# DLRM tower: seventh one-hot table, two-part float32r table split on VectorE, four-slot one-hot ring, gather groups of four

A Trainium2 kernel in raw Bass, reviewed for correctness before it was run.

## The reference

~~~python
import numpy as np
import jax
import jax.numpy as jnp
def _softmax(x, axis=-1):
    return jax.nn.softmax(x, axis=axis)
def _gelu(x):
    return jax.nn.gelu(x, approximate=True)
def _silu(x):
    return jax.nn.silu(x)
def _sigmoid(x):
    return jax.nn.sigmoid(x)
def _layernorm(x, axis=-1, eps=1e-05):
    m = jnp.mean(x, axis=axis, keepdims=True)
    v = jnp.var(x, axis=axis, keepdims=True)
    return (x - m) / jnp.sqrt(v + eps)
def _scatter_add(tgt, idx, src, axis=0):
    return tgt.at[idx].add(src)
def _segment_sum(src, seg, n):
    return jax.ops.segment_sum(src, seg, n)
kernel_name = 'mk_dlrm_tower_d1_rec_r8_ae0b7b'
def setup_inputs(seed: int=0):
    np.random.seed(seed)
    _w = jnp.asarray
    def _rec_inputs():
        import jax
        import jax.numpy as jnp
        _tk = jax.random.key(seed)
        dense_ctx = jax.random.normal(jax.random.fold_in(_tk, 190), (2048, 16), jnp.float32)
        ids = jnp.stack([jax.random.randint(jax.random.fold_in(_tk, 200 + f), (2048,), 0, v, jnp.int32) for f, v in enumerate([1250, 1000, 1250, 1250, 1000, 125000, 1000, 1250, 1000, 1250, 1250, 1250, 1000, 1250, 1250, 12500, 12500, 1000, 1250, 1250, 1250, 1250, 1250, 12500, 12500, 12500, 1250])], axis=1)
        tbl_0 = 0.05 * jax.random.normal(jax.random.fold_in(_tk, 500 + 0), (1250, 128), jnp.float32)
        tbl_1 = 0.05 * jax.random.normal(jax.random.fold_in(_tk, 500 + 1), (1000, 128), jnp.float32)
        tbl_2 = 0.05 * jax.random.normal(jax.random.fold_in(_tk, 500 + 2), (1250, 128), jnp.float32)
        tbl_3 = 0.05 * jax.random.normal(jax.random.fold_in(_tk, 500 + 3), (1250, 128), jnp.float32)
        tbl_4 = 0.05 * jax.random.normal(jax.random.fold_in(_tk, 500 + 4), (1000, 128), jnp.float32)
        tbl_5 = 0.05 * jax.random.normal(jax.random.fold_in(_tk, 500 + 5), (125000, 128), jnp.float32)
        tbl_6 = 0.05 * jax.random.normal(jax.random.fold_in(_tk, 500 + 6), (1000, 128), jnp.float32)
        tbl_7 = 0.05 * jax.random.normal(jax.random.fold_in(_tk, 500 + 7), (1250, 128), jnp.float32)
        tbl_8 = 0.05 * jax.random.normal(jax.random.fold_in(_tk, 500 + 8), (1000, 128), jnp.float32)
        tbl_9 = 0.05 * jax.random.normal(jax.random.fold_in(_tk, 500 + 9), (1250, 128), jnp.float32)
        tbl_10 = 0.05 * jax.random.normal(jax.random.fold_in(_tk, 500 + 10), (1250, 128), jnp.float32)
        tbl_11 = 0.05 * jax.random.normal(jax.random.fold_in(_tk, 500 + 11), (1250, 128), jnp.float32)
        tbl_12 = 0.05 * jax.random.normal(jax.random.fold_in(_tk, 500 + 12), (1000, 128), jnp.float32)
        tbl_13 = 0.05 * jax.random.normal(jax.random.fold_in(_tk, 500 + 13), (1250, 128), jnp.float32)
        tbl_14 = 0.05 * jax.random.normal(jax.random.fold_in(_tk, 500 + 14), (1250, 128), jnp.float32)
        tbl_15 = 0.05 * jax.random.normal(jax.random.fold_in(_tk, 500 + 15), (12500, 128), jnp.float32)
        tbl_16 = 0.05 * jax.random.normal(jax.random.fold_in(_tk, 500 + 16), (12500, 128), jnp.float32)
        tbl_17 = 0.05 * jax.random.normal(jax.random.fold_in(_tk, 500 + 17), (1000, 128), jnp.float32)
        tbl_18 = 0.05 * jax.random.normal(jax.random.fold_in(_tk, 500 + 18), (1250, 128), jnp.float32)
        tbl_19 = 0.05 * jax.random.normal(jax.random.fold_in(_tk, 500 + 19), (1250, 128), jnp.float32)
        tbl_20 = 0.05 * jax.random.normal(jax.random.fold_in(_tk, 500 + 20), (1250, 128), jnp.float32)
        tbl_21 = 0.05 * jax.random.normal(jax.random.fold_in(_tk, 500 + 21), (1250, 128), jnp.float32)
        tbl_22 = 0.05 * jax.random.normal(jax.random.fold_in(_tk, 500 + 22), (1250, 128), jnp.float32)
        tbl_23 = 0.05 * jax.random.normal(jax.random.fold_in(_tk, 500 + 23), (12500, 128), jnp.float32)
        tbl_24 = 0.05 * jax.random.normal(jax.random.fold_in(_tk, 500 + 24), (12500, 128), jnp.float32)
        tbl_25 = 0.05 * jax.random.normal(jax.random.fold_in(_tk, 500 + 25), (12500, 128), jnp.float32)
        tbl_26 = 0.05 * jax.random.normal(jax.random.fold_in(_tk, 500 + 26), (1250, 128), jnp.float32)
        _rk = jax.random.fold_in(_tk, 7)
        W_top1 = 0.0521996 * jax.random.normal(jax.random.fold_in(_tk, 801), (367, 512), jnp.float32)
        W_top2 = 0.0441942 * jax.random.normal(jax.random.fold_in(_tk, 802), (512, 256), jnp.float32)
        W_top3 = 0.0625 * jax.random.normal(jax.random.fold_in(_tk, 803), (256, 1), jnp.float32)
        b_top1 = jnp.zeros((512,), jnp.float32)
        b_top2 = jnp.zeros((256,), jnp.float32)
        return (dense_ctx, ids, tbl_0, tbl_1, tbl_2, tbl_3, tbl_4, tbl_5, tbl_6, tbl_7, tbl_8, tbl_9, tbl_10, tbl_11, tbl_12, tbl_13, tbl_14, tbl_15, tbl_16, tbl_17, tbl_18, tbl_19, tbl_20, tbl_21, tbl_22, tbl_23, tbl_24, tbl_25, tbl_26, W_top1, b_top1, W_top2, b_top2, W_top3)
    dense_ctx, ids, tbl_0, tbl_1, tbl_2, tbl_3, tbl_4, tbl_5, tbl_6, tbl_7, tbl_8, tbl_9, tbl_10, tbl_11, tbl_12, tbl_13, tbl_14, tbl_15, tbl_16, tbl_17, tbl_18, tbl_19, tbl_20, tbl_21, tbl_22, tbl_23, tbl_24, tbl_25, tbl_26, W_top1, b_top1, W_top2, b_top2, W_top3 = _rec_inputs()
    def _L0_rec_setup():
        import jax, jax.numpy as jnp
        import numpy as np
        NUM_FEATURES = 27
        EMBED_DIM = 128
        BATCH = 4096
        key = jax.random.key(seed)
        inputs = jax.random.normal(key, (BATCH, NUM_FEATURES, EMBED_DIM), dtype=jnp.float32)
        return {'inputs': inputs}
    _L0_rec_all = _L0_rec_setup()
    _L0_rec_in = {k: v for k, v in _L0_rec_all.items() if k in ()}
    del _L0_rec_all
    return {'dense_ctx': dense_ctx, 'ids': ids, 'tbl_0': tbl_0, 'tbl_1': tbl_1, 'tbl_2': tbl_2, 'tbl_3': tbl_3, 'tbl_4': tbl_4, 'tbl_5': tbl_5, 'tbl_6': tbl_6, 'tbl_7': tbl_7, 'tbl_8': tbl_8, 'tbl_9': tbl_9, 'tbl_10': tbl_10, 'tbl_11': tbl_11, 'tbl_12': tbl_12, 'tbl_13': tbl_13, 'tbl_14': tbl_14, 'tbl_15': tbl_15, 'tbl_16': tbl_16, 'tbl_17': tbl_17, 'tbl_18': tbl_18, 'tbl_19': tbl_19, 'tbl_20': tbl_20, 'tbl_21': tbl_21, 'tbl_22': tbl_22, 'tbl_23': tbl_23, 'tbl_24': tbl_24, 'tbl_25': tbl_25, 'tbl_26': tbl_26, 'W_top1': W_top1, 'b_top1': b_top1, 'W_top2': W_top2, 'b_top2': b_top2, 'W_top3': W_top3}
def reference(dense_ctx, ids, tbl_0, tbl_1, tbl_2, tbl_3, tbl_4, tbl_5, tbl_6, tbl_7, tbl_8, tbl_9, tbl_10, tbl_11, tbl_12, tbl_13, tbl_14, tbl_15, tbl_16, tbl_17, tbl_18, tbl_19, tbl_20, tbl_21, tbl_22, tbl_23, tbl_24, tbl_25, tbl_26, W_top1, b_top1, W_top2, b_top2, W_top3):
    import jax
    import jax.numpy as jnp
    def _L0_rec_ref(inputs):
        import jax, jax.numpy as jnp
        import numpy as np
        NUM_FEATURES = 27
        EMBED_DIM = 128
        BATCH = 4096
        interactions = jnp.einsum('bnd,bmd->bnm', inputs, inputs)
        n = inputs.shape[1]
        i, j = jnp.triu_indices(n, k=1)
        return interactions[:, i, j]
    e = jnp.stack([tbl_0[ids[:, 0]], tbl_1[ids[:, 1]], tbl_2[ids[:, 2]], tbl_3[ids[:, 3]], tbl_4[ids[:, 4]], tbl_5[ids[:, 5]], tbl_6[ids[:, 6]], tbl_7[ids[:, 7]], tbl_8[ids[:, 8]], tbl_9[ids[:, 9]], tbl_10[ids[:, 10]], tbl_11[ids[:, 11]], tbl_12[ids[:, 12]], tbl_13[ids[:, 13]], tbl_14[ids[:, 14]], tbl_15[ids[:, 15]], tbl_16[ids[:, 16]], tbl_17[ids[:, 17]], tbl_18[ids[:, 18]], tbl_19[ids[:, 19]], tbl_20[ids[:, 20]], tbl_21[ids[:, 21]], tbl_22[ids[:, 22]], tbl_23[ids[:, 23]], tbl_24[ids[:, 24]], tbl_25[ids[:, 25]], tbl_26[ids[:, 26]]], axis=1)
    z = _L0_rec_ref(e)
    z = z.reshape(z.shape[0], -1)
    h = jnp.concatenate([z, dense_ctx], axis=1)
    h = jnp.maximum(h @ W_top1 + b_top1, 0.0)
    h = jnp.maximum(h @ W_top2 + b_top2, 0.0)
    y = h @ W_top3
    return y
_drawn_inputs = setup_inputs
def setup_inputs(seed=0):
    import zlib
    import numpy as np
    out = dict(_drawn_inputs(seed))
    spreads = {'b_top1': (0.0, 0.1), 'b_top2': (0.0, 0.1)}
    factors = {}
    for name, (base, spread) in spreads.items():
        noise = np.random.default_rng([zlib.crc32(name.encode()), seed]).standard_normal(out[name].shape)
        drawn = base * np.exp(spread * noise) if base else spread * noise
        out[name] = jnp.asarray(drawn.astype(out[name].dtype))
    for name, factor in factors.items():
        out[name] = (out[name] * factor).astype(out[name].dtype)
    return out
~~~

## The kernel before

This version passed the check below.

~~~python
import numpy as np
import concourse.bass as bass
from concourse import mybir
from contextlib import ExitStack
P = 128
BATCH, NF, D, ND = 2048, 27, 128, 16
ROWS = [1250, 1000, 1250, 1250, 1000, 125000, 1000, 1250, 1000, 1250, 1250, 1250, 1000, 1250, 1250,
        12500, 12500, 1000, 1250, 1250, 1250, 1250, 1250, 12500, 12500, 12500, 1250]
H1, H2 = 512, 256
NOH = 6
ONEHOT = sorted(range(NF), key=lambda f: ROWS[f])[:NOH]
GATHER = [f for f in range(NF) if f not in ONEHOT]
ORDER = GATHER + ONEHOT
NG = len(GATHER)
KR = 125
KT = [ROWS[f] // KR for f in ONEHOT]
PARTS = 3
PAIR = 2 * P
NPAIR = BATCH // PAIR
FG = 3
TG = NG // FG
GATHERED = 16 * FG
FP = 32
GS = P // 4
GB = 4
NGB = GS // GB
HALF = (NF - 1) // 2
NZ = NF * HALF
ZROW = NF + HALF
NIN = NZ + ND
KC = -(-NIN // P)
LAST = NIN - (KC - 1) * P
def first_layer_rows():
    i, j = np.triu_indices(NF, k=1)
    number = {(int(a), int(b)): n for n, (a, b) in enumerate(zip(i, j))}
    rows = []
    for a in range(NF):
        for k in range(1, HALF + 1):
            x, y = ORDER[a], ORDER[(a + k) % NF]
            rows.append(number[min(x, y), max(x, y)])
    return rows + list(range(NZ, NIN))
def wait(eng, sem, value):
    if not isinstance(value, int) or value > 0:
        eng.wait_ge(sem, value)
def dlrm_tower(nc, ids, ids_t, dense, tables, w1, b1, w2, b2, w3, out):
    fp32, bf16, fp16, i32 = mybir.dt.float32, mybir.dt.bfloat16, mybir.dt.float16, mybir.dt.int32
    ALU, ACT = mybir.AluOpType, mybir.ActivationFunctionType
    ctx = ExitStack()
    with ctx:
        def sb(name, shape, dt):
            return ctx.enter_context(nc.sbuf_tensor(name, shape, dt))
        def sem(name):
            return ctx.enter_context(nc.semaphore(name))
        rows = [sb(f"rows{s}", [P, NG, D], fp32) for s in range(2)]
        emb = sb("emb", [P, 2 * P * FP], fp32)
        emb_g = emb[:, :].rearrange("p (s g q f) -> p s g q f", s=2, g=GS, q=4)
        emb_w = emb[:, :].rearrange("p (s g q f) -> p s f q g", s=2, g=GS, q=4)
        raw = [sb(f"raw{s}", [KR, max(KT), D], fp32) for s in range(2)]
        tab = [sb(f"tab{f}", [KR, PARTS, KT[f], D], bf16) for f in range(NOH)]
        onehot = [sb(f"onehot{f}", [KR, KT[f], PAIR], bf16) for f in range(NOH)]
        idx = [sb(f"idx{s}", [P, NF], i32) for s in range(2)]
        idb = sb("idb", [KR, NOH, PAIR], i32)
        idh = sb("idh", [KR, NOH, PAIR], fp16)
        rown_i = sb("rown_i", [KR, sum(sorted(set(KT)))], i32)
        rown = sb("rown", [KR, sum(sorted(set(KT)))], fp32)
        ident = sb("ident", [P, P], fp32)
        gram = [sb(f"gram{s}", [P, GS, NF], fp32) for s in range(2)]
        zrow = sb("zrow", [P, NF, ZROW], fp32)
        zin = [sb(f"zin{s}", [P, KC * P], fp32) for s in range(2)]
        h0 = sb("h0", [P, KC, PAIR], fp32)
        h1 = sb("h1", [P, H1 // P, PAIR], fp32)
        h2 = sb("h2", [P, H2 // P, PAIR], fp32)
        ysb = sb("ysb", [1, BATCH], fp32)
        w1s = sb("w1s", [P, KC, H1], fp32)
        w2s = sb("w2s", [P, H1 // P, H2], fp32)
        w3s = sb("w3s", [P, H2 // P], fp32)
        b1s = sb("b1s", [P, H1 // P], fp32)
        b2s = sb("b2s", [P, H2 // P], fp32)
        def bank(name):
            return ctx.enter_context(nc.psum_tensor(name, [P, 512], fp32))
        tb = [bank(f"tb{i}") for i in range(2)]
        gb = [bank(f"gb{i}") for i in range(2)]
        xb = [bank(f"xb{i}") for i in range(2)]
        mb = [bank(f"mb{i}") for i in range(2)]
        s_ident = sem("identity_built")
        s_rowi = sem("row_numbers_built")
        s_rown = sem("row_numbers_cast")
        s_zero = sem("pads_zeroed")
        s_idx = [sem(f"ids_loaded{s}") for s in range(2)]
        s_idb = sem("onehot_ids_loaded")
        s_idh = sem("onehot_ids_cast")
        s_free = sem("rows_free")
        s_oh = sem("onehot_made")
        s_raw = [sem(f"table_loaded{s}") for s in range(2)]
        s_hi = sem("table_high")
        s_rest = sem("table_rest")
        s_mid = sem("table_mid")
        s_tab = sem("table_split")
        s_wts = sem("weights_loaded")
        s_rows = [[sem(f"gathered{s}_{g}") for g in range(TG)] for s in range(2)]
        s_t, s_tf = sem("transposed"), sem("transposed_copied")
        s_g = sem("gram_done")
        s_gf = [sem(f"gram_copied{i}") for i in range(2)]
        s_x = [sem(f"x_done{i}") for i in range(2)]
        s_xf = [sem(f"x_copied{i}") for i in range(2)]
        s_m, s_mf = sem("layer_done"), sem("layer_copied")
        s_zt, s_zd, s_z = sem("products_turned"), sem("products_repeated"), sem("inputs_packed")
        s_dense = [sem(f"dense_loaded{s}") for s in range(2)]
        s_out = sem("out_stored")
        X = [0, 0, 1, 0, 1, 0]
        def x_onehot(p, f):
            return p * 4 + [1, 2, 1, 3, 2, 4][f]
        def x1_inputs(p, s):
            return p * 4 + 3 + s
        tcol = {t: sum(x for x in sorted(set(KT)) if x < t) for t in set(KT)}
        block = ctx.enter_context(nc.Block())
        @block.sync
        def _(sp):
            def load_ids(p, s):
                sp.dma_start(idx[s][:, :], ids[bass.ds((p * 2 + s) * P, P), :]).then_inc(s_idx[s], 16)
            def load_onehot_ids(p):
                src = ids_t[:, bass.ds(p * PAIR, PAIR)].rearrange("(o f) b -> o f b", o=1).to_broadcast([KR, NOH, PAIR])
                sp.dma_start(idb[:, :, :], src).then_inc(s_idb, 16)
            def load_dense(p, s):
                wait(sp, s_x[1], x1_inputs(p - 1, s))
                sp.dma_start(zin[s][:, NZ:NIN], dense[bass.ds((p * 2 + s) * P, P), :]).then_inc(s_dense[s], 16)
            def step(p, last):
                load_dense(p, 0)
                if not last:
                    sp.wait_ge(s_idh, p + 1)
                    load_onehot_ids(p + 1)
                    for g in range(TG):
                        sp.wait_ge(s_rows[0][g], (p + 1) * GATHERED)
                    load_ids(p + 1, 0)
                load_dense(p, 1)
                if not last:
                    for g in range(TG):
                        sp.wait_ge(s_rows[1][g], (p + 1) * GATHERED)
                    load_ids(p + 1, 1)
            load_ids(0, 0)
            load_ids(0, 1)
            load_onehot_ids(0)
            for f in range(NOH):
                if f >= 2:
                    sp.wait_ge(s_tab, f - 1)
                src = tables[ONEHOT[f]].rearrange("(p t) d -> p t d", t=KT[f])
                sp.dma_start(raw[f % 2][:, 0:KT[f], :], src).then_inc(s_raw[f % 2], 16)
            sp.dma_start(w1s[:, 0:KC - 1, :], w1[0:(KC - 1) * P, :].rearrange("(c p) n -> p c n", p=P)).then_inc(s_wts, 16)
            sp.dma_start(w1s[0:LAST, KC - 1, :], w1[(KC - 1) * P:NIN, :]).then_inc(s_wts, 16)
            sp.dma_start(w2s[:, :, :], w2.rearrange("(c p) n -> p c n", p=P)).then_inc(s_wts, 16)
            sp.dma_start(w3s[:, :], w3).then_inc(s_wts, 16)
            sp.dma_start(b1s[:, :], b1).then_inc(s_wts, 16)
            sp.dma_start(b2s[:, :], b2).then_inc(s_wts, 16)
            step(0, False)
            with sp.Fori(1, NPAIR - 1) as p:
                step(p, False)
            step(NPAIR - 1, True)
            sp.wait_ge(s_mf, 4 * NPAIR)
            sp.dma_start(out.rearrange("b o -> o b"), ysb[:, :]).then_inc(s_out, 16)
            sp.wait_ge(s_out, 16)
        @block.gpsimd
        def _(pool):
            def gather(p, s):
                pool.wait_ge(s_idx[s], p * 16 + 16)
                for g in range(TG):
                    wait(pool, s_t, (p - 1) * 2 * TG + s * TG + g + 1)
                    pool.sem_inc(s_free, 1)
                    for j in range(FG * g, FG * g + FG):
                        f = GATHER[j]
                        pool.indirect_dma_start(
                            out=rows[s][:, j, :], out_offset=None, in_=tables[f][:, :],
                            in_offset=bass.IndirectOffsetOnAxis(ap=idx[s][:, f:f + 1], axis=0),
                        ).then_inc(s_rows[s][g], 16)
            for t in sorted(set(KT)):
                pool.iota(rown_i[:, tcol[t]:tcol[t] + t], pattern=[[1, t]], base=0, channel_multiplier=t).then_inc(s_rowi, 1)
            pool.memset(ident[:, :], 0.0).then_inc(s_ident, 1)
            pool.wait_ge(s_ident, 1)
            pool.affine_select(out=ident[:, :], in_=ident[:, :], compare_op=ALU.not_equal, fill=1.0, base=0,
                               pattern=[[-1, P]], channel_multiplier=1).then_inc(s_ident, 1)
            for s in range(2):
                gather(0, s)
            with pool.Fori(1, NPAIR) as p:
                for s in range(2):
                    gather(p, s)
        @block.vector
        def _(dve):
            def make_onehot(p, f):
                if f == 0:
                    dve.wait_ge(s_idh, p + 1)
                wait(dve, s_x[X[f]], x_onehot(p - 1, f))
                for t in range(KT[f]):
                    ins = dve.tensor_scalar(onehot[f][:, t, :], idh[:, f, :],
                                            rown[:, tcol[KT[f]] + t:tcol[KT[f]] + t + 1], None, ALU.is_equal)
                ins.then_inc(s_oh, 1)
            def copy_gram(p, s, k):
                dve.wait_ge(s_g, p * 16 + s * NGB + k + 1)
                if k == 1:
                    wait(dve, s_zt, (p - 1) * 2 + s + 1)
                for q in range(4):
                    ins = dve.tensor_copy(
                        gram[s][32 * q:32 * q + 32, GB * k:GB * k + GB, :],
                        gb[1][32 * q:32 * q + 32, 0:GB * 4 * NF].rearrange("p (g c) -> p g c", g=GB)[:, :, NF * q:NF * q + NF])
                ins.then_inc(s_gf[1], 1)
            def pack_inputs(p, s):
                n = p * 2 + s
                dve.wait_ge(s_gf[0], p * 8 + 4 * s + 4)
                dve.wait_ge(s_gf[1], p * 8 + 4 * s + 4)
                wait(dve, s_z, n)
                dve.transpose(zrow[:, :, 0:FP], gram[s][:, :, :].rearrange("p g f -> p f g")).then_inc(s_zt, 1)
                dve.wait_ge(s_zt, n + 1)
                dve.tensor_copy(zrow[:, HALF + 1:NF, NF:ZROW], zrow[:, HALF + 1:NF, 0:HALF]).then_inc(s_zd, 1)
                dve.wait_ge(s_zd, n + 1)
                wait(dve, s_x[1], x1_inputs(p - 1, s))
                flat = zrow[:, :, :].rearrange("p a c -> p (a c)")
                diagonal = bass.AP(tensor=flat.tensor, offset=flat.offset + 1,
                                   ap=[list(flat.ap[0]), [ZROW + 1, NF], [1, HALF]])
                dve.tensor_copy(zin[s][:, 0:NZ].rearrange("p (a k) -> p a k", a=NF), diagonal).then_inc(s_z, 1)
            def step(p, last):
                if not last:
                    for f in range(NOH):
                        make_onehot(p + 1, f)
                for s in range(2):
                    for k in range(1, NGB, 2):
                        copy_gram(p, s, k)
                    pack_inputs(p, s)
            for s in range(2):
                dve.memset(zin[s][:, NIN:KC * P], 0.0)
            dve.memset(emb[:, :].rearrange("p (b f) -> p b f", f=FP)[:, :, NF:FP], 0.0).then_inc(s_zero, 1)
            dve.wait_ge(s_rowi, len(set(KT)))
            dve.tensor_copy(rown[:, :], rown_i[:, :]).then_inc(s_rown, 1)
            dve.wait_ge(s_rown, 1)
            for f in range(NOH):
                make_onehot(0, f)
                w = raw[f % 2][:, 0:KT[f], :]
                dve.wait_ge(s_hi, f + 1)
                dve.tensor_tensor(w, w, tab[f][:, 0, :, :], ALU.subtract).then_inc(s_rest, 1)
                dve.wait_ge(s_mid, f + 1)
                dve.tensor_tensor(tab[f][:, 2, :, :], w, tab[f][:, 1, :, :], ALU.subtract).then_inc(s_tab, 1)
            step(0, False)
            with dve.Fori(1, NPAIR - 1) as p:
                step(p, False)
            step(NPAIR - 1, True)
        @block.scalar
        def _(act):
            def cast_ids(p):
                act.wait_ge(s_idb, p * 16 + 16)
                wait(act, s_oh, p * NOH)
                act.activation(idh[:, :, :], idb[:, :, :], ACT.Copy).then_inc(s_idh, 1)
            def copy_onehot(p, f):
                act.wait_ge(s_x[X[f]], x_onehot(p, f))
                if f == 0:
                    wait(act, s_g, p * 16)
                act.activation(emb_w[:, :, NG + f, :, :], xb[X[f]][:, 0:PAIR].rearrange("p (s q g) -> p s q g", s=2, q=4),
                               ACT.Copy).then_inc(s_xf[X[f]], 1)
            def copy_transposed(p, s, g):
                act.wait_ge(s_t, p * 2 * TG + s * TG + g + 1)
                act.activation(emb_w[:, s, FG * g:FG * g + FG, :, :],
                               tb[(s * TG + g) % 2][:, 0:FG * P].rearrange("p (f q b) -> p f q b", f=FG, q=4), ACT.Copy).then_inc(s_tf, 1)
            def copy_gram(p, s, k):
                act.wait_ge(s_g, p * 16 + s * NGB + k + 1)
                if k == 0:
                    wait(act, s_zt, (p - 1) * 2 + s + 1)
                for q in range(4):
                    ins = act.activation(
                        gram[s][32 * q:32 * q + 32, GB * k:GB * k + GB, :],
                        gb[0][32 * q:32 * q + 32, 0:GB * 4 * NF].rearrange("p (g c) -> p g c", g=GB)[:, :, NF * q:NF * q + NF],
                        ACT.Copy)
                ins.then_inc(s_gf[0], 1)
            def copy_inputs(p, s):
                act.wait_ge(s_x[1], x1_inputs(p, s))
                if s == 0:
                    wait(act, s_m, p * 4 - 2)
                act.activation(h0[:, :, s * P:s * P + P], xb[1][:, 0:KC * P].rearrange("p (c b) -> p c b", c=KC),
                               ACT.Copy).then_inc(s_xf[1], 1)
            def copy_layer(p, u):
                act.wait_ge(s_m, p * 4 + u + 1)
                if u < 2:
                    for c in range(2):
                        ins = act.activation(h1[:, 2 * u + c, :], mb[u][:, c * PAIR:c * PAIR + PAIR], ACT.Relu,
                                             bias=b1s[:, 2 * u + c:2 * u + c + 1])
                elif u == 2:
                    for c in range(2):
                        ins = act.activation(h2[:, c, :], mb[0][:, c * PAIR:c * PAIR + PAIR], ACT.Relu, bias=b2s[:, c:c + 1])
                else:
                    ins = act.activation(ysb[:, bass.ds(p * PAIR, PAIR)], mb[1][0:1, 0:PAIR], ACT.Copy)
                ins.then_inc(s_mf, 1)
            def step(p, first, last):
                copy_onehot(p, 0)
                if not last:
                    cast_ids(p + 1)
                copy_transposed(p, 0, 0)
                copy_transposed(p, 0, 1)
                copy_onehot(p, 1)
                if not first:
                    copy_inputs(p - 1, 1)
                copy_transposed(p, 0, 2)
                copy_transposed(p, 0, 3)
                copy_onehot(p, 2)
                if not first:
                    copy_layer(p - 1, 0)
                    copy_layer(p - 1, 1)
                copy_onehot(p, 3)
                if not first:
                    copy_layer(p - 1, 2)
                copy_transposed(p, 0, 4)
                copy_onehot(p, 4)
                if not first:
                    copy_layer(p - 1, 3)
                copy_transposed(p, 0, 5)
                copy_transposed(p, 0, 6)
                copy_onehot(p, 5)
                copy_transposed(p, 1, 0)
                copy_transposed(p, 1, 1)
                for k in range(0, NGB - 2, 2):
                    copy_gram(p, 0, k)
                    copy_transposed(p, 1, 2 + k // 2)
                copy_gram(p, 0, NGB - 2)
                copy_transposed(p, 1, 5)
                copy_transposed(p, 1, 6)
                for k in range(0, NGB, 2):
                    copy_gram(p, 1, k)
                    if k == NGB // 2:
                        copy_inputs(p, 0)
            cast_ids(0)
            for f in range(NOH):
                w = raw[f % 2][:, 0:KT[f], :]
                act.wait_ge(s_raw[f % 2], 16 * (f // 2 + 1))
                act.activation(tab[f][:, 0, :, :], w, ACT.Copy).then_inc(s_hi, 1)
                act.wait_ge(s_rest, f + 1)
                act.activation(tab[f][:, 1, :, :], w, ACT.Copy).then_inc(s_mid, 1)
            act.wait_ge(s_zero, 1)
            step(0, True, False)
            with act.Fori(1, NPAIR - 1) as p:
                step(p, False, False)
            step(NPAIR - 1, False, True)
            copy_inputs(NPAIR - 1, 1)
            for u in range(4):
                copy_layer(NPAIR - 1, u)
        @block.tensor
        def _(pe):
            def lookup(p, f, first=False):
                pe.wait_ge(s_oh, p * NOH + f + 1)
                if first:
                    pe.wait_ge(s_tab, f + 1)
                wait(pe, s_xf[X[f]], x_onehot(p, f) - 1)
                n = KT[f] * PARTS
                for i in range(n):
                    t, part = divmod(i, PARTS)
                    ins = pe.matmul(xb[X[f]][:, 0:PAIR], tab[f][:, part, t, :], onehot[f][:, t, :],
                                    start=(i == 0), stop=(i == n - 1))
                ins.then_inc(s_x[X[f]], 1)
            def transpose_rows(p, s, g):
                pe.wait_ge(s_rows[s][g], (p + 1) * GATHERED)
                wait(pe, s_tf, p * 2 * TG + s * TG + g - 1)
                for j in range(FG):
                    ins = pe.transpose(tb[(s * TG + g) % 2][:, j * P:j * P + P], rows[s][:, FG * g + j, :], ident[:, :])
                ins.then_inc(s_t, 1)
            def gram_products(p, s, k):
                if k == 0:
                    pe.wait_ge(s_tf, p * 2 * TG + s * TG + TG)
                    pe.wait_ge(s_xf[0], x_onehot(p, NOH - 1))
                    pe.wait_ge(s_xf[1], x_onehot(p, NOH - 2))
                wait(pe, s_gf[k % 2], p * 8 + 4 * s + k // 2)
                for j in range(GB):
                    x = emb_g[:, s, GB * k + j, :, :]
                    ins = pe.matmul(gb[k % 2][:, j * 4 * NF:(j + 1) * 4 * NF], x.rearrange("p q f -> p (q f)"), x[:, :, 0:NF],
                                    start=True, stop=True)
                ins.then_inc(s_g, 1)
            def transpose_inputs(p, s):
                pe.wait_ge(s_z, p * 2 + s + 1)
                pe.wait_ge(s_dense[s], p * 16 + 16)
                wait(pe, s_xf[1], x1_inputs(p, s) - 1)
                for c in range(KC):
                    ins = pe.transpose(xb[1][:, c * P:c * P + P], zin[s][:, c * P:c * P + P], ident[:, :])
                ins.then_inc(s_x[1], 1)
            def layer1(p, u):
                pe.wait_ge(s_xf[1], x1_inputs(p, 1))
                for c in (2 * u, 2 * u + 1):
                    for k in range(KC):
                        n = P if k < KC - 1 else LAST
                        ins = pe.matmul(mb[u][:, (c % 2) * PAIR:(c % 2 + 1) * PAIR], w1s[0:n, k, c * P:c * P + P],
                                        h0[0:n, k, :], start=(k == 0), stop=(k == KC - 1))
                ins.then_inc(s_m, 1)
            def layer2(p):
                pe.wait_ge(s_mf, p * 4 + 2)
                for c in range(H2 // P):
                    for k in range(H1 // P):
                        ins = pe.matmul(mb[0][:, c * PAIR:(c + 1) * PAIR], w2s[:, k, c * P:c * P + P], h1[:, k, :],
                                        start=(k == 0), stop=(k == H1 // P - 1))
                ins.then_inc(s_m, 1)
            def layer3(p):
                pe.wait_ge(s_mf, p * 4 + 3)
                for k in range(H2 // P):
                    ins = pe.matmul(mb[1][0:1, 0:PAIR], w3s[:, k:k + 1], h2[:, k, :], start=(k == 0), stop=(k == H2 // P - 1))
                ins.then_inc(s_m, 1)
            def step(p, first):
                lookup(p, 0, first)
                transpose_rows(p, 0, 0)
                transpose_rows(p, 0, 1)
                lookup(p, 1, first)
                if not first:
                    transpose_inputs(p - 1, 1)
                transpose_rows(p, 0, 2)
                transpose_rows(p, 0, 3)
                lookup(p, 2, first)
                if not first:
                    layer1(p - 1, 0)
                    layer1(p - 1, 1)
                lookup(p, 3, first)
                if not first:
                    layer2(p - 1)
                transpose_rows(p, 0, 4)
                lookup(p, 4, first)
                if not first:
                    layer3(p - 1)
                transpose_rows(p, 0, 5)
                transpose_rows(p, 0, 6)
                lookup(p, 5, first)
                transpose_rows(p, 1, 0)
                transpose_rows(p, 1, 1)
                for k in range(NGB):
                    gram_products(p, 0, k)
                    if k in (1, 3, 5):
                        transpose_rows(p, 1, 2 + k // 2)
                    if k == NGB - 2:
                        transpose_rows(p, 1, 5)
                        transpose_rows(p, 1, 6)
                for k in range(NGB):
                    gram_products(p, 1, k)
                    if k == NGB // 2:
                        transpose_inputs(p, 0)
            pe.wait_ge(s_ident, 2)
            pe.wait_ge(s_zero, 1)
            step(0, True)
            pe.wait_ge(s_wts, 16 * 6)
            with pe.Fori(1, NPAIR) as p:
                step(p, False)
            q = NPAIR - 1
            transpose_inputs(q, 1)
            layer1(q, 0)
            layer1(q, 1)
            layer2(q)
            layer3(q)
def kernel(**inputs):
    from concourse import bacc
    from concourse.bass_utils import run_bass_kernel_spmd
    ids = np.asarray(inputs["ids"])
    arrays = {"ids": ids, "ids_t": ids[:, ONEHOT].T, "dense": inputs["dense_ctx"],
              "w1": np.asarray(inputs["W_top1"])[first_layer_rows()], "b1": np.asarray(inputs["b_top1"]).reshape(-1, P).T,
              "w2": inputs["W_top2"], "b2": np.asarray(inputs["b_top2"]).reshape(-1, P).T,
              "w3": np.asarray(inputs["W_top3"]).reshape(-1, P).T}
    arrays.update({f"tbl_{f}": inputs[f"tbl_{f}"] for f in range(NF)})
    arrays = {k: np.ascontiguousarray(v) for k, v in arrays.items()}
    nc = bacc.Bacc("TRN2", target_bir_lowering=False, num_devices=1)
    ap = {k: nc.dram_tensor(k, v.shape, mybir.dt.from_np(v.dtype), kind="ExternalInput").ap() for k, v in arrays.items()}
    out = nc.dram_tensor("out", (BATCH, 1), mybir.dt.float32, kind="ExternalOutput").ap()
    dlrm_tower(nc, ap["ids"], ap["ids_t"], ap["dense"], [ap[f"tbl_{f}"] for f in range(NF)],
               ap["w1"], ap["b1"], ap["w2"], ap["b2"], ap["w3"], out)
    result = run_bass_kernel_spmd(nc, [arrays], core_ids=[0])
    return result.results[0]["out"]
~~~

## The change

The change moves one more small table from indirect gathers to one-hot matmuls, leaving 20 gathered features in five groups of four. Each one-hot table is now held as two float32r parts instead of three bf16 parts: the top bits under the `UPPER` mask, and the exact remainder. This cuts the lookup matmuls per table chunk from three to two. To pay for the wider elements, one-hot masks share a ring of four buffers and the result row `ysb` reuses the table staging buffer `raw`. VectorE does the whole split, which frees ScalarE of that work.

~~~diff
--- before.py
+++ after.py
@@ -6,19 +6,21 @@
 BATCH, NF, D, ND = 2048, 27, 128, 16
 ROWS = [1250, 1000, 1250, 1250, 1000, 125000, 1000, 1250, 1000, 1250, 1250, 1250, 1000, 1250, 1250,
         12500, 12500, 1000, 1250, 1250, 1250, 1250, 1250, 12500, 12500, 12500, 1250]
 H1, H2 = 512, 256
-NOH = 6
+NOH = 7
 ONEHOT = sorted(range(NF), key=lambda f: ROWS[f])[:NOH]
 GATHER = [f for f in range(NF) if f not in ONEHOT]
 ORDER = GATHER + ONEHOT
 NG = len(GATHER)
 KR = 125
 KT = [ROWS[f] // KR for f in ONEHOT]
-PARTS = 3
+PARTS = 2
+UPPER = -1 << 12
+RING = 4
 PAIR = 2 * P
 NPAIR = BATCH // PAIR
-FG = 3
+FG = 4
 TG = NG // FG
 GATHERED = 16 * FG
 FP = 32
 GS = P // 4
@@ -42,9 +44,9 @@
 def wait(eng, sem, value):
     if not isinstance(value, int) or value > 0:
         eng.wait_ge(sem, value)
 def dlrm_tower(nc, ids, ids_t, dense, tables, w1, b1, w2, b2, w3, out):
-    fp32, bf16, fp16, i32 = mybir.dt.float32, mybir.dt.bfloat16, mybir.dt.float16, mybir.dt.int32
+    fp32, fp32r, fp16, i32 = mybir.dt.float32, mybir.dt.float32r, mybir.dt.float16, mybir.dt.int32
     ALU, ACT = mybir.AluOpType, mybir.ActivationFunctionType
     ctx = ExitStack()
     with ctx:
         def sb(name, shape, dt):
@@ -54,11 +56,12 @@
         rows = [sb(f"rows{s}", [P, NG, D], fp32) for s in range(2)]
         emb = sb("emb", [P, 2 * P * FP], fp32)
         emb_g = emb[:, :].rearrange("p (s g q f) -> p s g q f", s=2, g=GS, q=4)
         emb_w = emb[:, :].rearrange("p (s g q f) -> p s f q g", s=2, g=GS, q=4)
-        raw = [sb(f"raw{s}", [KR, max(KT), D], fp32) for s in range(2)]
-        tab = [sb(f"tab{f}", [KR, PARTS, KT[f], D], bf16) for f in range(NOH)]
-        onehot = [sb(f"onehot{f}", [KR, KT[f], PAIR], bf16) for f in range(NOH)]
+        raw = sb("raw", [KR, 2, max(KT), D], fp32)
+        upper = sb("upper", [KR, max(KT), D], fp32)
+        tab = [sb(f"tab{f}", [KR, PARTS, KT[f], D], fp32r) for f in range(NOH)]
+        onehot = [sb(f"onehot{b}", [KR, max(KT[b::RING]), PAIR], fp32r) for b in range(RING)]
         idx = [sb(f"idx{s}", [P, NF], i32) for s in range(2)]
         idb = sb("idb", [KR, NOH, PAIR], i32)
         idh = sb("idh", [KR, NOH, PAIR], fp16)
         rown_i = sb("rown_i", [KR, sum(sorted(set(KT)))], i32)
@@ -69,9 +72,9 @@
         zin = [sb(f"zin{s}", [P, KC * P], fp32) for s in range(2)]
         h0 = sb("h0", [P, KC, PAIR], fp32)
         h1 = sb("h1", [P, H1 // P, PAIR], fp32)
         h2 = sb("h2", [P, H2 // P, PAIR], fp32)
-        ysb = sb("ysb", [1, BATCH], fp32)
+        ysb = raw[0:1, :, :, :].rearrange("p s t d -> p (s t d)")[:, 0:BATCH]
         w1s = sb("w1s", [P, KC, H1], fp32)
         w2s = sb("w2s", [P, H1 // P, H2], fp32)
         w3s = sb("w3s", [P, H2 // P], fp32)
         b1s = sb("b1s", [P, H1 // P], fp32)
@@ -91,11 +94,9 @@
         s_idh = sem("onehot_ids_cast")
         s_free = sem("rows_free")
         s_oh = sem("onehot_made")
         s_raw = [sem(f"table_loaded{s}") for s in range(2)]
-        s_hi = sem("table_high")
-        s_rest = sem("table_rest")
-        s_mid = sem("table_mid")
+        s_up = sem("table_masked")
         s_tab = sem("table_split")
         s_wts = sem("weights_loaded")
         s_rows = [[sem(f"gathered{s}_{g}") for g in range(TG)] for s in range(2)]
         s_t, s_tf = sem("transposed"), sem("transposed_copied")
@@ -106,13 +107,13 @@
         s_m, s_mf = sem("layer_done"), sem("layer_copied")
         s_zt, s_zd, s_z = sem("products_turned"), sem("products_repeated"), sem("inputs_packed")
         s_dense = [sem(f"dense_loaded{s}") for s in range(2)]
         s_out = sem("out_stored")
-        X = [0, 0, 1, 0, 1, 0]
+        X = [0, 0, 1, 0, 1, 0, 1]
         def x_onehot(p, f):
-            return p * 4 + [1, 2, 1, 3, 2, 4][f]
+            return p * (5 if X[f] else 4) + [1, 2, 1, 3, 2, 4, 3][f]
         def x1_inputs(p, s):
-            return p * 4 + 3 + s
+            return p * 5 + 4 + s
         tcol = {t: sum(x for x in sorted(set(KT)) if x < t) for t in set(KT)}
         block = ctx.enter_context(nc.Block())
         @block.sync
         def _(sp):
@@ -143,9 +144,9 @@
             for f in range(NOH):
                 if f >= 2:
                     sp.wait_ge(s_tab, f - 1)
                 src = tables[ONEHOT[f]].rearrange("(p t) d -> p t d", t=KT[f])
-                sp.dma_start(raw[f % 2][:, 0:KT[f], :], src).then_inc(s_raw[f % 2], 16)
+                sp.dma_start(raw[:, f % 2, 0:KT[f], :], src).then_inc(s_raw[f % 2], 16)
             sp.dma_start(w1s[:, 0:KC - 1, :], w1[0:(KC - 1) * P, :].rearrange("(c p) n -> p c n", p=P)).then_inc(s_wts, 16)
             sp.dma_start(w1s[0:LAST, KC - 1, :], w1[(KC - 1) * P:NIN, :]).then_inc(s_wts, 16)
             sp.dma_start(w2s[:, :, :], w2.rearrange("(c p) n -> p c n", p=P)).then_inc(s_wts, 16)
             sp.dma_start(w3s[:, :], w3).then_inc(s_wts, 16)
@@ -183,14 +184,26 @@
                 for s in range(2):
                     gather(p, s)
         @block.vector
         def _(dve):
+            def split_table(f):
+                w, u = raw[:, f % 2, 0:KT[f], :], upper[:, 0:KT[f], :]
+                dve.wait_ge(s_raw[f % 2], 16 * (f // 2 + 1))
+                wait(dve, s_tab, 2 * f)
+                dve.tensor_scalar(u.bitcast(i32), w.bitcast(i32), UPPER, None, ALU.bitwise_and).then_inc(s_up, 1)
+                dve.wait_ge(s_up, f + 1)
+                dve.tensor_tensor(tab[f][:, 1, :, :], w, u, ALU.subtract).then_inc(s_tab, 1)
+                dve.tensor_copy(tab[f][:, 0, :, :], u).then_inc(s_tab, 1)
             def make_onehot(p, f):
                 if f == 0:
                     dve.wait_ge(s_idh, p + 1)
-                wait(dve, s_x[X[f]], x_onehot(p - 1, f))
+                if f >= RING:
+                    dve.wait_ge(s_x[X[f - RING]], x_onehot(p, f - RING))
+                else:
+                    before = f + RING if f + RING < NOH else f
+                    wait(dve, s_x[X[before]], x_onehot(p - 1, before))
                 for t in range(KT[f]):
-                    ins = dve.tensor_scalar(onehot[f][:, t, :], idh[:, f, :],
+                    ins = dve.tensor_scalar(onehot[f % RING][:, t, :], idh[:, f, :],
                                             rown[:, tcol[KT[f]] + t:tcol[KT[f]] + t + 1], None, ALU.is_equal)
                 ins.then_inc(s_oh, 1)
             def copy_gram(p, s, k):
                 dve.wait_ge(s_g, p * 16 + s * NGB + k + 1)
@@ -214,33 +227,38 @@
                 flat = zrow[:, :, :].rearrange("p a c -> p (a c)")
                 diagonal = bass.AP(tensor=flat.tensor, offset=flat.offset + 1,
                                    ap=[list(flat.ap[0]), [ZROW + 1, NF], [1, HALF]])
                 dve.tensor_copy(zin[s][:, 0:NZ].rearrange("p (a k) -> p a k", a=NF), diagonal).then_inc(s_z, 1)
-            def step(p, last):
+            def step(p, first, last):
+                if not first:
+                    for f in range(RING, NOH):
+                        make_onehot(p, f)
                 if not last:
-                    for f in range(NOH):
-                        make_onehot(p + 1, f)
+                    make_onehot(p + 1, 0)
+                    make_onehot(p + 1, 1)
                 for s in range(2):
                     for k in range(1, NGB, 2):
                         copy_gram(p, s, k)
                     pack_inputs(p, s)
+                if not last:
+                    make_onehot(p + 1, 2)
+                    make_onehot(p + 1, 3)
             for s in range(2):
                 dve.memset(zin[s][:, NIN:KC * P], 0.0)
             dve.memset(emb[:, :].rearrange("p (b f) -> p b f", f=FP)[:, :, NF:FP], 0.0).then_inc(s_zero, 1)
             dve.wait_ge(s_rowi, len(set(KT)))
             dve.tensor_copy(rown[:, :], rown_i[:, :]).then_inc(s_rown, 1)
             dve.wait_ge(s_rown, 1)
             for f in range(NOH):
-                make_onehot(0, f)
-                w = raw[f % 2][:, 0:KT[f], :]
-                dve.wait_ge(s_hi, f + 1)
-                dve.tensor_tensor(w, w, tab[f][:, 0, :, :], ALU.subtract).then_inc(s_rest, 1)
-                dve.wait_ge(s_mid, f + 1)
-                dve.tensor_tensor(tab[f][:, 2, :, :], w, tab[f][:, 1, :, :], ALU.subtract).then_inc(s_tab, 1)
-            step(0, False)
+                if f < RING:
+                    make_onehot(0, f)
+                split_table(f)
+                if f >= RING:
+                    make_onehot(0, f)
+            step(0, True, False)
             with dve.Fori(1, NPAIR - 1) as p:
-                step(p, False)
-            step(NPAIR - 1, True)
+                step(p, False, False)
+            step(NPAIR - 1, False, True)
         @block.scalar
         def _(act):
             def cast_ids(p):
                 act.wait_ge(s_idb, p * 16 + 16)
@@ -285,50 +303,43 @@
                     ins = act.activation(ysb[:, bass.ds(p * PAIR, PAIR)], mb[1][0:1, 0:PAIR], ACT.Copy)
                 ins.then_inc(s_mf, 1)
             def step(p, first, last):
                 copy_onehot(p, 0)
-                if not last:
-                    cast_ids(p + 1)
                 copy_transposed(p, 0, 0)
                 copy_transposed(p, 0, 1)
                 copy_onehot(p, 1)
                 if not first:
                     copy_inputs(p - 1, 1)
                 copy_transposed(p, 0, 2)
-                copy_transposed(p, 0, 3)
                 copy_onehot(p, 2)
                 if not first:
                     copy_layer(p - 1, 0)
                     copy_layer(p - 1, 1)
                 copy_onehot(p, 3)
                 if not first:
                     copy_layer(p - 1, 2)
+                copy_transposed(p, 0, 3)
+                if not last and not first:
+                    cast_ids(p + 1)
+                copy_onehot(p, 4)
+                if not first:
+                    copy_layer(p - 1, 3)
                 copy_transposed(p, 0, 4)
-                copy_onehot(p, 4)
-                if not first:
-                    copy_layer(p - 1, 3)
-                copy_transposed(p, 0, 5)
-                copy_transposed(p, 0, 6)
                 copy_onehot(p, 5)
+                if first:
+                    cast_ids(p + 1)
+                copy_onehot(p, 6)
                 copy_transposed(p, 1, 0)
                 copy_transposed(p, 1, 1)
-                for k in range(0, NGB - 2, 2):
+                for k in range(0, NGB, 2):
                     copy_gram(p, 0, k)
-                    copy_transposed(p, 1, 2 + k // 2)
-                copy_gram(p, 0, NGB - 2)
-                copy_transposed(p, 1, 5)
-                copy_transposed(p, 1, 6)
+                    if k < NGB - 2:
+                        copy_transposed(p, 1, 2 + k // 2)
                 for k in range(0, NGB, 2):
                     copy_gram(p, 1, k)
                     if k == NGB // 2:
                         copy_inputs(p, 0)
             cast_ids(0)
-            for f in range(NOH):
-                w = raw[f % 2][:, 0:KT[f], :]
-                act.wait_ge(s_raw[f % 2], 16 * (f // 2 + 1))
-                act.activation(tab[f][:, 0, :, :], w, ACT.Copy).then_inc(s_hi, 1)
-                act.wait_ge(s_rest, f + 1)
-                act.activation(tab[f][:, 1, :, :], w, ACT.Copy).then_inc(s_mid, 1)
             act.wait_ge(s_zero, 1)
             step(0, True, False)
             with act.Fori(1, NPAIR - 1) as p:
                 step(p, False, False)
@@ -340,14 +351,14 @@
         def _(pe):
             def lookup(p, f, first=False):
                 pe.wait_ge(s_oh, p * NOH + f + 1)
                 if first:
-                    pe.wait_ge(s_tab, f + 1)
+                    pe.wait_ge(s_tab, 2 * f + 2)
                 wait(pe, s_xf[X[f]], x_onehot(p, f) - 1)
                 n = KT[f] * PARTS
                 for i in range(n):
                     t, part = divmod(i, PARTS)
-                    ins = pe.matmul(xb[X[f]][:, 0:PAIR], tab[f][:, part, t, :], onehot[f][:, t, :],
+                    ins = pe.matmul(xb[X[f]][:, 0:PAIR], tab[f][:, part, t, :], onehot[f % RING][:, t, :],
                                     start=(i == 0), stop=(i == n - 1))
                 ins.then_inc(s_x[X[f]], 1)
             def transpose_rows(p, s, g):
                 pe.wait_ge(s_rows[s][g], (p + 1) * GATHERED)
@@ -400,32 +411,28 @@
                 lookup(p, 1, first)
                 if not first:
                     transpose_inputs(p - 1, 1)
                 transpose_rows(p, 0, 2)
-                transpose_rows(p, 0, 3)
                 lookup(p, 2, first)
                 if not first:
                     layer1(p - 1, 0)
                     layer1(p - 1, 1)
                 lookup(p, 3, first)
                 if not first:
                     layer2(p - 1)
+                transpose_rows(p, 0, 3)
+                lookup(p, 4, first)
+                if not first:
+                    layer3(p - 1)
                 transpose_rows(p, 0, 4)
-                lookup(p, 4, first)
-                if not first:
-                    layer3(p - 1)
-                transpose_rows(p, 0, 5)
-                transpose_rows(p, 0, 6)
                 lookup(p, 5, first)
+                lookup(p, 6, first)
                 transpose_rows(p, 1, 0)
                 transpose_rows(p, 1, 1)
                 for k in range(NGB):
                     gram_products(p, 0, k)
                     if k in (1, 3, 5):
                         transpose_rows(p, 1, 2 + k // 2)
-                    if k == NGB - 2:
-                        transpose_rows(p, 1, 5)
-                        transpose_rows(p, 1, 6)
                 for k in range(NGB):
                     gram_products(p, 1, k)
                     if k == NGB // 2:
                         transpose_inputs(p, 0)
~~~

## The check

The check is the build for the chip, then a run in the instruction-level simulator with its race detector on. The run must end, and the outputs must be finite and agree with the reference within bounds. The ways it can end:

A. it passes
B. a data race: two accesses to the same memory (SBUF, PSUM or DRAM) that nothing orders, a PSUM bank conflict among them
C. a semaphore race: a wait that different increments can meet, or an increment or clear that is not ordered with a wait and can change what the wait sees
D. deadlock or hang: instructions wait on each other for ever, whether the build finds the cycle, the simulator stops, or the run times out
E. NaN or inf turns up in an output or on the way
F. wrong values: finite, but they differ from the reference by more than the check allows
G. a read of memory that was never written or still holds another tile's data, or an access out of bounds
H. the build refuses the kernel: no space, an operand or instruction that the hardware rules do not allow, or a check of the builder such as low-precision accumulation
I. the chip stops the program with an error

## The review, before the run

**Table staging `raw` (least trust).** SP writes slot `f % 2` by DMA. VectorE reads it in `split_table`, first in the AND and then in the subtract. SP's reuse guard is still `sp.wait_ge(s_tab, f - 1)`.

That guard was right when each table raised `s_tab` once. Now both the subtract and the `tensor_copy` do `.then_inc(s_tab, 1)`, so a table adds two. PE (`2 * f + 2`) and VectorE (`2 * f`) were rescaled; SP was not.

Before load f may overwrite its slot, the subtract of table f-2 must be done, which means `s_tab >= 2f - 3`:

| f | waits for | needs |
|---|---|---|
| 2 | 1 | 1 |
| 3 | 2 | 3 |
| 4 | 3 | 5 |
| 5 | 4 | 7 |
| 6 | 5 | 9 |

At f=3, `s_tab` is 2 as soon as table 0 is finished. SP then loads table 3 into slot 1. VectorE is still in `make_onehot(0, 1)` and afterwards runs the AND and subtract of table 1 on that slot, and nothing orders these reads with the write.

SP also has no edge from load 1's completion, so the two DMA writes to slot 1 are unordered too. The Trainium skill's "DMA: Bandwidth & Descriptors" says that sharing a queue does not order two DMAs. Loads 1 and 3 also share `s_raw[1]`, so the wait for 16 can be met by a mixture of both. A semaphore complaint is therefore possible, but the memory conflict comes with the write itself.

**Gram wait (second fault, later).** `gram_products` is unchanged:
- `pe.wait_ge(s_xf[0], x_onehot(p, NOH - 1))`
- `pe.wait_ge(s_xf[1], x_onehot(p, NOH - 2))`

With seven tables, f=6 is on bank 1 and f=5 on bank 0, so each count is applied to the other bank's semaphore. At p=0 PE waits for `s_xf[1] >= 4`, but only the copies for f=2, 4 and 6 have raised it, to 3. The fourth increment is `copy_inputs(0, 0)`, which needs `transpose_inputs(0, 0)`, and PE issues that after these grams. PE would stop for ever in pair 0. This lies behind all seven table splits, so the `raw` conflict is met first.

**Checked and found safe**
- SBUF: about 208,232 bytes per partition. The Trainium skill's "SBUF — State Buffer" leaves about 208 KiB (212,992 bytes), so it fits with `ysb` folded into `raw`.
- `ysb` over `raw`: its first write follows `layer3(0)`, which PE issues after waiting for `s_tab >= 14`. The flattened row has 2560 elements for 2048 outputs.
- `upper`: the AND waits for `s_tab >= 2f`, and the subtract and copy wait for `s_up >= f + 1`.
- One-hot ring: f=4, 5, 6 wait for lookups 0, 1, 2 of the same pair. The next pair's 0, 1, 2, 3 wait for lookups 4, 5, 6, 3.
- `s_oh`: VectorE's order gives count 7p+f+1, as `lookup` expects. `cast_ids(p + 1)` waits for 7(p+1) before it overwrites `idh`.
- `s_x`: bank 0 gets four per pair. Bank 1 gets three lookups and two input transposes, matching `p * 5 + 4 + s`.
- `tb`: ten groups per pair keep parity, and four transposes fill 512 fp32 columns, one bank.
- Row numbers: set {8, 10} gives 18 columns, two iotas and a wait for 2. 125*10 = 1250 rows.
- Numerics: the mask leaves 11 explicit mantissa bits. The remainder has at most 12 significant bits, so the two parts rebuild the fp32 value if float32r keeps that many.
- Types: both matmul operands are written as float32r by VectorE. The AND uses int32 views on both sides.

The early conflict on `raw` should be reported before the hang. If races are only reported after the run ends, the hang would show instead.

A 1%, B 67%, C 10%, D 15%, E 0%, F 2%, G 1%, H 4%, I 0%

Forecast: B.

## The result

The version failed with a data race.

~~~text
RaceCondition: Single-core race (core 0)
WRITE(raw) without proper synchronization with prior op WRITE(raw) that updates table_loaded1 to 16, but this WRITE only waited on table_loaded1 >= 0. Both are SDMA packets (numbered per (queue, engine) ring, over the whole run, in the order their producers registered them): prior is packets on HWDGE queue of SP (qSPDynamicHW) engines 0,1,2,3,4 (#4 on engine 0); current is packets on HWDGE queue of SP (qSPDynamicHW) engines 0,1,2,3,4 (#6 on engine 0): same ring (engine 0), but no packet from #4 up to (not including) #6 carries DMB or WB, and a bit on the later packet itself orders nothing befo [cut]
Prior Instruction I-56 :  SP DMACopy out=[dt.float32@raw_set+1280:[[2560, 125], [1, 1024]]] in=[dt.float32@tbl_4_set:[[1024, 125], [1, 1024]]] queue=qSPDynamicHW mode=Copy oob_is_err=True cce_op=AluOpType.bypass single_packet=False ant_dge_precooked=True  update:S[table_loaded1]+=16
Current Instruction I-60 :  SP DMACopy wait:S[table_split]>=2 out=[dt.float32@raw_set+1280:[[2560, 125], [1, 1024]]] in=[dt.float32@tbl_8_set:[[1024, 125], [1, 1024]]] queue=qSPDynamicHW mode=Copy oob_is_err=True cce_op=AluOpType.bypass single_packet=False ant_dge_precooked=True  update:S[table_loaded1]+=16
~~~

## The repair

A later version passed the same check. Against the failing version:

~~~diff
--- before.py
+++ after.py
@@ -143,7 +143,7 @@
             load_onehot_ids(0)
             for f in range(NOH):
                 if f >= 2:
-                    sp.wait_ge(s_tab, f - 1)
+                    sp.wait_ge(s_tab, 2 * f - 2)
                 src = tables[ONEHOT[f]].rearrange("(p t) d -> p t d", t=KT[f])
                 sp.dma_start(raw[:, f % 2, 0:KT[f], :], src).then_inc(s_raw[f % 2], 16)
             sp.dma_start(w1s[:, 0:KC - 1, :], w1[0:(KC - 1) * P, :].rearrange("(c p) n -> p c n", p=P)).then_inc(s_wts, 16)
@@ -369,8 +369,8 @@
             def gram_products(p, s, k):
                 if k == 0:
                     pe.wait_ge(s_tf, p * 2 * TG + s * TG + TG)
-                    pe.wait_ge(s_xf[0], x_onehot(p, NOH - 1))
-                    pe.wait_ge(s_xf[1], x_onehot(p, NOH - 2))
+                    pe.wait_ge(s_xf[X[NOH - 2]], x_onehot(p, NOH - 2))
+                    pe.wait_ge(s_xf[X[NOH - 1]], x_onehot(p, NOH - 1))
                 wait(pe, s_gf[k % 2], p * 8 + 4 * s + k // 2)
                 for j in range(GB):
                     x = emb_g[:, s, GB * k + j, :, :]
~~~

## Which parts matter

Each of these was run through the same check:

- only the part of the repair at lines 146 to 146 (from `sp.wait_ge(s_tab, f - 1)`) of the failing version: deadlocked ("DeadlockException: Deadlock detected! / simulate(): machine quiescent with 61 timeline(s) still parked — deadlock: /   core 0 I-1015: parked on SemWait { wait: SyncWait { sync_type: semaphore, id: 127, ant_name: Some("gram_done"), wait_mode: sem_ge_imm, wait_value: Some(1), wait_reg: None }, receive_overhead_ns: 8 }")
- only the part of the repair at lines 372 to 373 (from `pe.wait_ge(s_xf[0], x_onehot(p, NOH - 1))`) of the failing version: failed with a data race, as before

## Why

**The fault.** `split_table` raises `s_tab` twice per table. The subtract ends in `.then_inc(s_tab, 1)`, and so does the `tensor_copy` after it. SP's guard on the staging buffer still counts one per table: `sp.wait_ge(s_tab, f - 1)`. The waits on the other engines count two per table: PE's was rescaled to `2 * f + 2`, and VectorE's, which the change adds, uses `2 * f`.

**How the message arises.** `ONEHOT` begins 1, 4, 6, 8, so `tbl_4` is table f=1 and `tbl_8` is table f=3. Both go to slot 1 of `raw`, which is offset 1280 (10 * 128) in both printed instructions. I-60 carries `wait:S[table_split]>=2`, which is f - 1 at f=3.

1. VectorE runs `make_onehot(0, 0)` and `split_table(0)`. The two increments bring `s_tab` to 2.
2. Up to there, of the two `s_raw` semaphores, VectorE has waited on `s_raw[0]` only. Its wait on `s_raw[1]` stands in `split_table(1)`, later in its program.
3. SP's wait for 2 is met, and SP issues load 3 into slot 1.

No chain of waits leads from the completion of load 1 to load 3. The tool says just that: the write "only waited on table_loaded1 >= 0", although the earlier write raises that semaphore to 16. The two DMAs share a ring, and the tool does not take that as an order. By the code, VectorE's AND and subtract of table 1 are not ordered with load 3 either. The printed report names only the two writes.

Load f needs the subtract of table f-2, so `s_tab` must reach 2f - 3. The old guard gives f - 1. The two agree at f=2 and differ from f=3 on (2 against 3, then 3 against 5, 4 against 7, 5 against 9).

**The repair of this fault.** `sp.wait_ge(s_tab, 2 * f - 2)` waits until tables 0 to f-2 are wholly split. Each split stands behind VectorE's wait on `s_raw[f % 2]`. The wait therefore carries both the earlier load's completion and VectorE's reads over to SP. That is a cure, not a silenced check. It asks for one increment more than needed, since the last `tensor_copy` reads `upper` and not `raw`. By the code 2f - 3 would also do (not run).

**The other part of the repair.** Lines 372 to 373 have nothing to do with the race: with them alone, the run failed with the same race. They remove a second fault that the race hid. With line 146 alone, the run deadlocked.

In `gram_products(0, 0, 0)`, PE waits for `s_xf[1]` to reach `x_onehot(0, 5)`, which is 4 because table 5 is on bank 0. The bank 1 copies of tables 2, 4 and 6 bring it to 3. The fourth increment comes from `copy_inputs(0, 0)`, which needs `transpose_inputs(0, 0)`. PE issues that after `gram_products(0, 1, 4)`, well behind the place where it stands.

ScalarE also stands earlier than `copy_inputs(0, 0)`, at `copy_gram(0, 0, 0)`, waiting for `s_g` to reach 1. That fits the printed wait on `gram_done` with value 1. The repaired lines take the bank from `X[...]` of the same table, so count and semaphore match again.

**Not settled.** The deadlock text prints one parked wait of 61, and PE's wait is not among what is shown. No run shows whether loads 4 to 6 or VectorE's reads would also be reported.

## On a chip

By the code, load 3 may land on table 1's bytes before VectorE has read them, which would put wrong rows into `tab[1]`; the Trainium skill's "DMA: Bandwidth & Descriptors" also says that two DMAs on one queue are not ordered and that a shared semaphore can be filled by a mixture of both. Whether the timing would bring this about is not run. The mismatched gram wait would by the code stop this version on a chip in pair 0 in any case.

## The review in hindsight

The forecast was right, and so was the place. What decided it was counting the increments per table and checking each engine's wait against them: "PE (`2 * f + 2`) and VectorE (`2 * f`) were rescaled; SP was not." The table then put the first shortfall at f=3, which is the load the tool named.

The step "SP also has no edge from load 1's completion, so the two DMA writes to slot 1 are unordered too" describes the pair the tool printed. The review listed VectorE's reads first, but both conflicts are B.

It also found the mismatched gram wait with the right numbers (4 wanted, 3 available) and ordered the two faults correctly, because the grams come after all seven splits. The run with line 146 alone confirms that a deadlock lay behind the race. One wording is off: VectorE's wait on `s_tab` was not rescaled but added by the change. The conclusion about SP does not depend on it.

## What to carry to other kernels

When a change alters how many times a unit of work raises a semaphore, list every wait on that semaphore on every engine and recompute each threshold; here PE's wait was rescaled, VectorE's new wait was written for the new count, and SP's guard was left at the old one. When the number of items or their assignment to banks changes, check each wait that pairs a fixed semaphore index with a count taken from a table, such as `s_xf[0]` with `NOH - 1`. Do not stop at the first fault: repairing the race alone turned this run into a deadlock.
